# A change to a kernel

A Trainium2 kernel in Tile for eight cores. Each change is traced through the code before it is run; then its result is given, and at the end why.

## The reference

~~~python
import numpy as np
import jax
import jax.numpy as jnp
def _softmax(x, axis=-1):
    return jax.nn.softmax(x, axis=axis)
def _gelu(x):
    return jax.nn.gelu(x, approximate=True)
def _silu(x):
    return jax.nn.silu(x)
def _sigmoid(x):
    return jax.nn.sigmoid(x)
def _layernorm(x, axis=-1, eps=1e-05):
    m = jnp.mean(x, axis=axis, keepdims=True)
    v = jnp.var(x, axis=axis, keepdims=True)
    return (x - m) / jnp.sqrt(v + eps)
def _scatter_add(tgt, idx, src, axis=0):
    return tgt.at[idx].add(src)
def _segment_sum(src, seg, n):
    return jax.ops.segment_sum(src, seg, n)
kernel_name = 'mk_seq_postln_d1_jaxref_r8_7f47a7'
def setup_float32(seed: int=0):
    np.random.seed(seed)
    _w = jnp.asarray
    def _L0_attn_setup():
        import jax, jax.numpy as jnp
        import numpy as np
        import math
        D_MODEL, HEADS, KQ = (128, 16, 64)
        B, S = (4, 256)
        key = jax.random.key(0)
        k0, k1, k2, k3, k4 = jax.random.split(key, 5)
        scale = D_MODEL ** (-0.5)
        return {'x_BSE': jax.random.normal(k0, (B, S, D_MODEL), dtype=jnp.float32), 'w_q': jax.random.normal(k1, (D_MODEL, HEADS, KQ), dtype=jnp.float32) * scale, 'w_k': jax.random.normal(k2, (D_MODEL, HEADS, KQ), dtype=jnp.float32) * scale, 'w_v': jax.random.normal(k3, (D_MODEL, HEADS, KQ), dtype=jnp.float32) * scale, 'w_o': jax.random.normal(k4, (D_MODEL, HEADS, KQ), dtype=jnp.float32) * scale}
    _L0_attn_in = _L0_attn_setup()
    def _L0_ffn_setup():
        import jax, jax.numpy as jnp
        import numpy as np
        D_MODEL = 128
        EXPANSION = 4
        D_HIDDEN = D_MODEL * EXPANSION
        NUM_STAGES = int(np.log2(D_HIDDEN))
        def butterfly(y, weights, dim):
            lead = y.shape[:-1]
            for stage in range(weights.shape[0]):
                s = 2 ** stage
                nb = dim // (2 * s)
                yr = y.reshape(*lead, nb, 2, s)
                a = yr[..., 0, :]
                b = yr[..., 1, :]
                w = weights[stage].reshape(nb, s, 2, 2)
                na = w[..., 0, 0] * a + w[..., 0, 1] * b
                nb2 = w[..., 1, 0] * a + w[..., 1, 1] * b
                y = jnp.stack([na, nb2], axis=-2).reshape(*lead, dim)
            return y
        key = jax.random.key(0)
        ks = jax.random.split(key, 6)
        B, S = (4, 256)
        x = jax.random.normal(ks[0], (B, S, D_MODEL), jnp.float32)
        W_exp = jax.random.normal(ks[1], (D_MODEL, D_HIDDEN), jnp.float32) * 0.02
        b_exp = jnp.zeros((D_HIDDEN,), jnp.float32)
        up_weights = jax.random.normal(ks[2], (NUM_STAGES, D_HIDDEN // 2, 2, 2), jnp.float32) * 0.02
        up_bias = jnp.zeros((D_HIDDEN,), jnp.float32)
        down_weights = jax.random.normal(ks[3], (NUM_STAGES, D_HIDDEN // 2, 2, 2), jnp.float32) * 0.02
        W_con = jax.random.normal(ks[4], (D_HIDDEN, D_MODEL), jnp.float32) * 0.02
        b_con = jnp.zeros((D_MODEL,), jnp.float32)
        down_bias = jnp.zeros((D_MODEL,), jnp.float32)
        return dict(x=x, W_exp=W_exp, b_exp=b_exp, up_weights=up_weights, up_bias=up_bias, down_weights=down_weights, W_con=W_con, b_con=b_con, down_bias=down_bias)
    _L0_ffn_in = _L0_ffn_setup()
    _d = {'L0_attn_x_BSE': _L0_attn_in['x_BSE'], 'L0_attn_w_q': _L0_attn_in['w_q'], 'L0_attn_w_k': _L0_attn_in['w_k'], 'L0_attn_w_v': _L0_attn_in['w_v'], 'L0_attn_w_o': _L0_attn_in['w_o'], 'L0_ffn_W_exp': _L0_ffn_in['W_exp'], 'L0_ffn_b_exp': _L0_ffn_in['b_exp'], 'L0_ffn_up_weights': _L0_ffn_in['up_weights'], 'L0_ffn_up_bias': _L0_ffn_in['up_bias'], 'L0_ffn_down_weights': _L0_ffn_in['down_weights'], 'L0_ffn_W_con': _L0_ffn_in['W_con'], 'L0_ffn_b_con': _L0_ffn_in['b_con'], 'L0_ffn_down_bias': _L0_ffn_in['down_bias']}
    _x0 = _d['L0_attn_x_BSE']
    _d['L0_attn_x_BSE'] = jax.random.normal(jax.random.fold_in(jax.random.key(0), 1), (4, 1024, 128), dtype=_x0.dtype)
    del _x0
    return _d
def reference_float32(L0_attn_x_BSE, L0_attn_w_q, L0_attn_w_k, L0_attn_w_v, L0_attn_w_o, L0_ffn_W_exp, L0_ffn_b_exp, L0_ffn_up_weights, L0_ffn_up_bias, L0_ffn_down_weights, L0_ffn_W_con, L0_ffn_b_con, L0_ffn_down_bias):
    def _L0_attn_ref(x_BSE, w_q, w_k, w_v, w_o):
        import jax, jax.numpy as jnp
        import numpy as np
        import math
        D_MODEL, HEADS, KQ = (128, 16, 64)
        B, S = (4, 256)
        q_BSHK = jnp.einsum('BSE,EHK->BSHK', x_BSE, w_q)
        k_BMHK = jnp.einsum('BSE,EHK->BSHK', x_BSE, w_k)
        v_BMHK = jnp.einsum('BSE,EHK->BSHK', x_BSE, w_v)
        Kq = q_BSHK.shape[-1]
        logits_BSHM = jnp.einsum('BSHK,BMHK->BSHM', q_BSHK, k_BMHK) / math.sqrt(Kq)
        Sdim = logits_BSHM.shape[1]
        qpos = jnp.arange(Sdim)[:, None]
        mpos = jnp.arange(Sdim)[None, :]
        mask = jnp.where(qpos >= mpos, 0.0, -jnp.inf)[None, :, None, :]
        probs_BSHM = jax.nn.softmax(logits_BSHM + mask, axis=3)
        out_BSHK = jnp.einsum('BSHM,BMHK->BSHK', probs_BSHM, v_BMHK)
        return jnp.einsum('BSHK,EHK->BSE', out_BSHK, w_o)
    def _L0_ffn_ref(x, W_exp, b_exp, up_weights, up_bias, down_weights, W_con, b_con, down_bias):
        import jax, jax.numpy as jnp
        import numpy as np
        D_MODEL = 128
        EXPANSION = 4
        D_HIDDEN = D_MODEL * EXPANSION
        NUM_STAGES = int(np.log2(D_HIDDEN))
        def butterfly(y, weights, dim):
            lead = y.shape[:-1]
            for stage in range(weights.shape[0]):
                s = 2 ** stage
                nb = dim // (2 * s)
                yr = y.reshape(*lead, nb, 2, s)
                a = yr[..., 0, :]
                b = yr[..., 1, :]
                w = weights[stage].reshape(nb, s, 2, 2)
                na = w[..., 0, 0] * a + w[..., 0, 1] * b
                nb2 = w[..., 1, 0] * a + w[..., 1, 1] * b
                y = jnp.stack([na, nb2], axis=-2).reshape(*lead, dim)
            return y
        h = jnp.einsum('bsd,dh->bsh', x, W_exp) + b_exp
        h = butterfly(h, up_weights, D_HIDDEN)
        h = jax.nn.gelu(h + up_bias, approximate=False)
        h = butterfly(h, down_weights, D_HIDDEN)
        y = jnp.einsum('bsh,hd->bsd', h, W_con) + b_con
        return y + down_bias
    x = L0_attn_x_BSE
    x = _layernorm(x + _L0_attn_ref(x, L0_attn_w_q, L0_attn_w_k, L0_attn_w_v, L0_attn_w_o), axis=-1)
    x = _layernorm(x + _L0_ffn_ref(x, L0_ffn_W_exp, L0_ffn_b_exp, L0_ffn_up_weights, L0_ffn_up_bias, L0_ffn_down_weights, L0_ffn_W_con, L0_ffn_b_con, L0_ffn_down_bias), axis=-1)
    return x
_drawn_inputs = setup_float32
def setup_float32(seed=0):
    import zlib
    import numpy as np
    out = dict(_drawn_inputs(seed))
    spreads = {'L0_ffn_b_exp': (0.0, 0.1),
     'L0_ffn_up_bias': (0.0, 0.1),
     'L0_ffn_b_con': (0.0, 0.1),
     'L0_ffn_down_bias': (0.0, 0.1)}
    factors = {}
    for name, (base, spread) in spreads.items():
        noise = np.random.default_rng([zlib.crc32(name.encode()), seed]).standard_normal(out[name].shape)
        drawn = base * np.exp(spread * noise) if base else spread * noise
        out[name] = jnp.asarray(drawn.astype(out[name].dtype))
    for name, factor in factors.items():
        out[name] = (out[name] * factor).astype(out[name].dtype)
    return out
def setup_inputs():
    return {k: jnp.asarray(v).astype(jnp.bfloat16) for k, v in setup_float32(0).items()}
def reference(**inputs):
    out = reference_float32(**{k: v.astype(jnp.float32) for k, v in inputs.items()})
    return jax.tree.map(lambda v: v.astype(jnp.bfloat16), out)
~~~

## The kernel

This version passes the check below.

~~~python
from contextlib import ExitStack
import concourse.bass as bass
from concourse import mybir
from concourse.masks import make_identity
BF = mybir.dt.bfloat16
F32 = mybir.dt.float32
I32 = mybir.dt.int32
ALU = mybir.AluOpType
ACT = mybir.ActivationFunctionType
AX = mybir.AxisListType
PSUM = bass.MemoryType.PSUM
EPS = 1e-5
RG = [list(range(8))]
def input_shard_spec():
    return {
        "L0_attn_x_BSE": (("core_a", "core_b"), None, None),
        "L0_attn_w_q": (None, "hbm", None),
        "L0_attn_w_k": (None, "hbm", None),
        "L0_attn_w_v": (None, "hbm", None),
        "L0_attn_w_o": (None, "hbm", None),
    }
def kernel(tc, ins, outs):
    nc = tc.nc
    out = outs[0]
    x = ins["L0_attn_x_BSE"]
    with ExitStack() as es:
        cst = es.enter_context(tc.tile_pool(name="cst", bufs=1))
        wrk = es.enter_context(tc.tile_pool(name="wrk", bufs=3))
        ptp = es.enter_context(tc.tile_pool(name="ptp", bufs=6))
        sps = es.enter_context(tc.tile_pool(name="sps", bufs=2, space=PSUM))
        ops = es.enter_context(tc.tile_pool(name="ops", bufs=2, space=PSUM))
        mps = es.enter_context(tc.tile_pool(name="mps", bufs=2, space=PSUM))
        def misc(name="misc", dt=F32):
            return mps.tile([128, 512] if dt == F32 else [128, 1024], dt, name=name, tag="misc")
        ident = cst.tile([128, 128], BF, name="ident")
        make_identity(nc, ident[:])
        xk = cst.tile([128, 8, 128], BF, name="xk")
        wq = cst.tile([128, 512], BF, name="wq")
        wk = cst.tile([128, 512], BF, name="wk")
        wv = cst.tile([128, 512], BF, name="wv")
        wo = cst.tile([128, 512], BF, name="wo")
        def load_heads(eng, dst, key):
            eng.dma_start(out=dst[:], in_=ins[key][:, :, :].rearrange("e h k -> e (h k)"))
        nc.sync.dma_start(out=xk[:, 0:2, :], in_=x[0, 0:256, :].rearrange("(j p) d -> p j d", p=128))
        load_heads(nc.scalar, wk, "L0_attn_w_k")
        load_heads(nc.sync, wq, "L0_attn_w_q")
        load_heads(nc.scalar, wv, "L0_attn_w_v")
        nc.sync.dma_start(out=xk[:, 2:8, :], in_=x[0, 256:1024, :].rearrange("(j p) d -> p j d", p=128))
        load_heads(nc.sync, wo, "L0_attn_w_o")
        pid = nc.partition_id()
        par = pid % 2
        chunk = pid // 2
        other = chunk * 2 + (1 - par)
        nc.scalar.preload_act_table(ACT.Exp)
        wz = cst.tile([128, 128], BF, name="wz")
        nc.vector.memset(wz[:], 0.0)
        va = cst.tile([128, 8, 8, 65], BF, name="va")
        nc.gpsimd.memset(va[:, :, :, 64:65], 1.0)
        bw = [ins["L0_ffn_up_weights"], ins["L0_ffn_down_weights"]]
        wst = [cst.tile([128, 2, 2 ** s * 4], BF, name=f"wst{s}") for s in range(7)]
        for s in range(7):
            r = 2 ** s
            n = 64 // r
            for side in range(2):
                src = bw[side][s, bass.ds(chunk * 64, 64), :, :].rearrange("(n w) a b -> n (w a b)", w=r)
                nc.sync.dma_start(out=wst[s][:, side, :], in_=src.unsqueeze(1).to_broadcast([n, 2 * r, 4 * r]))
        w7 = cst.tile([128, 2, 2, 4], BF, name="w7")
        w8 = cst.tile([128, 2, 2, 4], BF, name="w8")
        for side in range(2):
            nc.sync.dma_start(out=w7[:, side, :, :], in_=bw[side][7, :, :, :].rearrange("(n p) a b -> p n (a b)", p=128))
            nc.sync.dma_start(out=w8[:, side, :, :], in_=bw[side][8, :, :, :].rearrange("(n p) a b -> p n (a b)", p=128))
        wexp = cst.tile([128, 128], BF, name="wexp")
        nc.sync.dma_start(out=wexp[:], in_=ins["L0_ffn_W_exp"][:, bass.ds(chunk * 128, 128)])
        wcon = cst.tile([128, 4, 128], BF, name="wcon")
        nc.sync.dma_start(out=wcon[:], in_=ins["L0_ffn_W_con"][:, :].rearrange("(c p) d -> p c d", p=128))
        bexp = cst.tile([128, 1], BF, name="bexp")
        upb = cst.tile([128, 4], BF, name="upb")
        brow = cst.tile([2, 128], BF, name="brow")
        with nc.allow_non_contiguous_dma(reason="small bias columns"):
            nc.sync.dma_start(out=bexp[:], in_=ins["L0_ffn_b_exp"][bass.ds(chunk * 128, 128)].rearrange("(p o) -> p o", o=1))
            nc.sync.dma_start(out=upb[:], in_=ins["L0_ffn_up_bias"][:].rearrange("(c p) -> p c", p=128))
        nc.sync.dma_start(out=brow[0:1, :], in_=ins["L0_ffn_b_con"][:].rearrange("(o d) -> o d", o=1))
        nc.sync.dma_start(out=brow[1:2, :], in_=ins["L0_ffn_down_bias"][:].rearrange("(o d) -> o d", o=1))
        hident = cst.tile([128, 128], BF, name="hident")
        nc.gpsimd.tensor_scalar(out=hident[:], in0=ident[:], scalar1=0.5, scalar2=None, op0=ALU.mult)
        nhalf = cst.tile([128, 4], F32, name="nhalf")
        nc.gpsimd.memset(nhalf[:], -0.5)
        ones2 = cst.tile([2, 128], BF, name="ones2")
        nc.gpsimd.memset(ones2[:], 1.0)
        xT = cst.tile([128, 1024], BF, name="xT")
        qT = cst.tile([128, 4, 1024], BF, name="qT")
        kT = cst.tile([128, 4, 1024], BF, name="kT")
        def evac(eng, dst, src):
            if eng == "a":
                nc.scalar.copy(dst, src)
            else:
                nc.vector.tensor_copy(dst, src)
        def proj_x(t, eng):
            ps = misc("xtp", BF)
            for b in range(2):
                nc.tensor.transpose(ps[:, b * 128:(b + 1) * 128], xk[:, 2 * t + b, :], ident[:])
            evac(eng, xT[:, 256 * t:256 * t + 256], ps[:, 0:256])
        def proj_qk(t, w, dst, hp0, n, eng):
            ps = misc("qkp")
            for i in range(n):
                hp = hp0 + i
                nc.tensor.matmul(ps[:, i * 256:(i + 1) * 256], lhsT=w[:, hp * 128:(hp + 1) * 128], rhs=xT[:, 256 * t:256 * t + 256], start=True, stop=True)
            evac(eng, dst[:, hp0:hp0 + n, 256 * t:256 * t + 256], ps[:, 0:n * 256].rearrange("p (n q) -> p n q", n=n))
        def proj_v(j, eng):
            ps = misc("vp")
            nc.tensor.matmul(ps[:], lhsT=xT[:, j * 128:(j + 1) * 128], rhs=wv[:], start=True, stop=True)
            evac(eng, va[:, j, :, 0:64], ps[:].rearrange("p (h k) -> p h k", h=8))
        woT = cst.tile([128, 4, 128], BF, name="woT")
        def proj_wo():
            ps = misc("wop", BF)
            for c in range(4):
                nc.tensor.transpose(ps[:, c * 128:(c + 1) * 128], wo[:, c * 128:(c + 1) * 128], ident[:])
            nc.vector.tensor_copy(woT[:].rearrange("p a b -> p (a b)"), ps[:, 0:512])
        def projections(t):
            e = "v"
            return [
                lambda: proj_x(t, e),
                lambda: proj_qk(t, wq, qT, 0, 2, e),
                lambda: proj_qk(t, wk, kT, 0, 2, e),
                lambda: proj_v(2 * t, e),
                lambda: proj_v(2 * t + 1, e),
                lambda: proj_qk(t, wq, qT, 2, 2, e),
                lambda: proj_qk(t, wk, kT, 2, 2, e),
            ]
        class Unit:
            pass
        units = []
        for t in range(4):
            for hp in range(4):
                order = list(range(t))
                order.insert(0 if t == 1 and hp == 3 else min(t, 1), None)
                for k, jp in enumerate(order):
                    u = Unit()
                    u.t, u.hp, u.jp = t, hp, jp
                    u.diag = jp is None
                    u.first = k == 0
                    u.last = k == t
                    units.append(u)
        def s_mm(u):
            t, hp = u.t, u.hp
            ps = sps.tile([128, 2, 512], F32, name="s", tag="s")
            p = ptp.tile([128, 2, 512], BF, name="pt", tag="pt")
            def mm(dst, hh, j, q0, n):
                r0 = hh * 64
                nc.tensor.matmul(dst, lhsT=kT[r0:r0 + 64, hp, j * 128:(j + 1) * 128], rhs=qT[r0:r0 + 64, hp, q0:q0 + n], start=True, stop=True, skip_group_check=True)
            if u.diag:
                for hh in range(2):
                    mm(ps[:, hh, 0:256], hh, 2 * t, 256 * t, 256)
                for hh in range(2):
                    mm(ps[:, hh, 256:384], hh, 2 * t + 1, 256 * t + 128, 128)
                nc.scalar.activation(p[:, :, 0:384], ps[:, :, 0:384], ACT.Exp, scale=0.125)
                pm = p[:].rearrange("p h (b q) -> p h b q", q=128)[:, :, 0::2, :]
                nc.gpsimd.affine_select(out=pm, in_=pm, pattern=[[0, 2], [0, 2], [1, 128]], compare_op=ALU.is_ge, fill=0.0, base=0, channel_multiplier=-1)
            else:
                for b in range(2):
                    for hh in range(2):
                        mm(ps[:, hh, b * 256:(b + 1) * 256], hh, 2 * u.jp + b, 256 * t, 256)
                nc.scalar.activation(p[:], ps[:], ACT.Exp, scale=0.125)
            u.p = p
        rall = [cst.tile([128, 4, 2, 2], F32, name=f"rall{t}") for t in range(4)]
        ot = [cst.tile([128, 4, 256], BF, name=f"ot{t}") for t in range(2)]
        obox = {}
        def av_mm(u):
            t, hp = u.t, u.hp
            if u.first:
                obox[(t, hp)] = ops.tile([128, 2, 2, 65], F32, name="o", tag="o")
            o = obox[(t, hp)]
            blocks = []
            for hh in range(2):
                if u.diag:
                    blocks += [(0, hh, 2 * t, 0), (1, hh, 2 * t, 128), (1, hh, 2 * t + 1, 256)]
                else:
                    blocks += [(qt, hh, 2 * u.jp + b, b * 256 + qt * 128) for b in range(2) for qt in range(2)]
            for i, (qt, hh, j, c0) in enumerate(blocks):
                nc.tensor.matmul(o[:, qt, hh, :], lhsT=u.p[:, hh, c0:c0 + 128], rhs=va[:, j, 2 * hp + hh, :], start=(u.first and i == 0), stop=u.last, skip_group_check=True)
            if u.last:
                r = rall[t][:, hp, :, :]
                nc.vector.reciprocal(r, o[:, :, :, 64])
                on = wrk.tile([128, 2, 2, 64], BF, name="on", tag="on")
                nc.vector.tensor_tensor(out=on[:], in0=o[:, :, :, 0:64], in1=r.unsqueeze(3).to_broadcast([128, 2, 2, 64]), op=ALU.mult)
                u.on = on
        def o_transpose(u):
            ps = misc("otp", BF)
            for qt in range(2):
                nc.tensor.transpose(ps[:, qt * 128:(qt + 1) * 128], u.on[:, qt, :, :].rearrange("p h k -> p (h k)"), ident[:])
            nc.vector.tensor_copy(ot[u.t % 2][:, u.hp, :], ps[:, 0:256])
        ysend = [cst.tile([128, 130], BF, name=f"ysend{t}") for t in range(4)]
        yrecv = [cst.tile([128, 8, 130], BF, name=f"yrecv{t}") for t in range(4)]
        yown = [cst.tile([128, 128], F32, name=f"yown{t}") for t in range(4)]
        pre = [cst.tile([128, 128], F32, name=f"pre{t}") for t in range(4)]
        x1T = cst.tile([128, 512], BF, name="x1T")
        of = [cst.tile([128, 128], BF, name=f"of{t}") for t in range(4)]
        for t in range(4):
            nc.gpsimd.memset(ysend[t][:, 128:130], 0.0)
        fm = cst.tile([128, 4], BF, name="fm")
        onec = cst.tile([128, 1], BF, name="onec")
        nc.gpsimd.memset(onec[:], 1.0)
        wsend = cst.tile([128, 260], BF, name="wsend")
        nc.gpsimd.memset(wsend[:], 0.0)
        wall = cst.tile([128, 8, 260], BF, name="wall")
        every = [cst.tile([128, 8, 128], BF, name=f"every{t}") for t in range(4)]
        def ln_stats(srcs):
            n = len(srcs)
            st = wrk.tile([128, n, 6], F32, name="st", tag=f"st{n}")
            mv = wrk.tile([128, n, 2], F32, name="mv", tag=f"mv{n}")
            rs = wrk.tile([128, n], F32, name="rs", tag=f"rs{n}")
            for i in range(n):
                nc.vector.bn_stats(out=st[:, i, :], in_=srcs[i])
            for i in range(n):
                nc.vector.bn_aggr(out=mv[:, i, :], in_=st[:, i, :])
            ve = wrk.tile([128, n], F32, name="ve", tag=f"ve{n}")
            nc.vector.tensor_scalar_add(ve[:], mv[:, :, 1], EPS)
            nc.gpsimd.tensor_tensor(rs[:], ve[:], nhalf[:, 0:n], op=ALU.pow)
            return srcs, mv, rs
        def ln_apply(a, dsts):
            srcs, mv, rs = a
            for i in range(len(srcs)):
                nc.vector.tensor_scalar(out=dsts[i], in0=srcs[i], scalar1=mv[:, i, 0:1], scalar2=rs[:, i:i + 1], op0=ALU.subtract, op1=ALU.mult)
        with tc.collective(replica_groups=RG, shared_outs=[wall[:]] + [b[:] for b in yrecv] + [e[:] for e in every], sems=9) as cc:
            def bcast(dst, src, k):
                inc = cc.remote_dma_broadcast_einops(dst[:], src[:], remote_sem=cc.sems[k], repeat="R p f -> S p R f")
                cc.wait_inc(cc.sems[k], inc, acquire=[dst[:]])
            def y_mm(y, t, hp):
                for qt in range(2):
                    yq = y[:, qt * 128:(qt + 1) * 128]
                    if hp is None:
                        lh = xT[:, 256 * t:256 * t + 256].rearrange("p (q two) -> p two q", two=2)[:, qt, :]
                        nc.tensor.matmul(yq, lhsT=lh, rhs=hident[:], start=(qt == 0), stop=False, skip_group_check=True)
                    else:
                        lh = ot[t % 2][:, hp, :].rearrange("p (q two) -> p two q", two=2)[:, qt, :]
                        nc.tensor.matmul(yq, lhsT=lh, rhs=woT[:, hp, :], start=False, stop=(hp == 3), skip_group_check=True)
            def finish_t(t):
                y = misc("y")
                y_mm(y, t, None)
                for hp in range(4):
                    y_mm(y, t, hp)
                flags_t(t)
                send_t(t, y)
                nc.vector.tensor_copy(yown[t][:], y[:, bass.ds(par * 128, 128)])
            def flags_t(t):
                rf = rall[t][:].rearrange("p a b c -> p (a b c)")
                g1 = wrk.tile([128, 16], F32, name="g1", tag="g1")
                g2 = wrk.tile([128, 16], F32, name="g2", tag="g2")
                nc.vector.tensor_scalar(out=g1[:], in0=rf, scalar1=1e-30, scalar2=None, op0=ALU.is_ge)
                nc.vector.scalar_tensor_tensor(out=g2[:], in0=rf, scalar=1e30, in1=g1[:], op0=ALU.is_le, op1=ALU.mult)
                nc.vector.tensor_reduce(out=ysend[t][:, 128:129], in_=g2[:], axis=AX.X, op=ALU.min)
            def send_t(t, y):
                nc.vector.tensor_copy(ysend[t][:, 0:128], y[:, bass.ds((1 - par) * 128, 128)])
                bcast(yrecv[t], ysend[t], t)
            def recv_t(t):
                nc.vector.tensor_tensor(out=pre[t][:], in0=yown[t][:], in1=yrecv[t][:, bass.ds(other, 1), 0:128].rearrange("p o d -> p (o d)"), op=ALU.add)
                nc.vector.tensor_reduce(out=fm[:, t:t + 1], in_=yrecv[t][:, :, 128], axis=AX.X, op=ALU.min)
            n1 = {}
            def norm1_stats(t):
                n1[t] = ln_stats([pre[t][:]])
            def norm1_apply(t):
                x1b = wrk.tile([128, 128], BF, name="x1b", tag="x1b")
                ln_apply(n1[t], [x1b[:]])
                n1[t] = x1b
            def norm1_tr(t):
                ps = misc("x1p", BF)
                nc.tensor.transpose(ps[:, 0:128], n1[t][:], ident[:])
                nc.vector.tensor_copy(x1T[:, t * 128:(t + 1) * 128], ps[:, 0:128])
            kk = cst.tile([128, 2, 2, 2, 2, 2], F32, name="kk")
            prep = {}
            def ffn_prep_pool():
                eng = nc.gpsimd
                m1 = cst.tile([128, 7], F32, name="m1")
                m0 = cst.tile([128, 7], F32, name="m0")
                idx = cst.tile([128, 1], I32, name="idx")
                nc.gpsimd.iota(idx[:], pattern=[[0, 1]], base=0, channel_multiplier=1)
                ib = cst.tile([128, 7], I32, name="ib")
                for s in range(7):
                    nc.vector.tensor_scalar(out=ib[:, s:s + 1], in0=idx[:], scalar1=s, scalar2=1, op0=ALU.logical_shift_right, op1=ALU.bitwise_and)
                nc.vector.tensor_copy(m1[:], ib[:])
                nc.vector.tensor_scalar(out=m0[:], in0=m1[:], scalar1=-1.0, scalar2=1.0, op0=ALU.mult, op1=ALU.add)
                yield
                tcur = None
                for s in range(7):
                    r = 2 ** s
                    w4 = wst[s][:].rearrange("p a (w o i) -> p a o w i", o=2, i=2)
                    sel = cst.tile([128, 2, 2, r], F32, name=f"sel{s}")
                    sel1 = cst.tile([128, 2, 2, r], F32, name=f"selb{s}")
                    eng.tensor_scalar(out=sel[:], in0=w4[:, :, :, :, 0], scalar1=m0[:, s:s + 1], scalar2=None, op0=ALU.mult)
                    if s > 4:
                        yield
                    eng.tensor_scalar(out=sel1[:], in0=w4[:, :, :, :, 1], scalar1=m1[:, s:s + 1], scalar2=None, op0=ALU.mult)
                    if s > 2:
                        yield
                    eng.tensor_tensor(sel[:], sel[:], sel1[:], op=ALU.add)
                    if s > 5:
                        yield
                    if tcur is None:
                        tcur = sel[:].rearrange("p a o w -> p a (o w)")
                    else:
                        tn = cst.tile([128, 2, 2, r], BF if s == 6 else F32, name=f"tn{s}")
                        for o in range(2):
                            eng.tensor_tensor(tn[:, :, o, :], tcur, sel[:, :, o, :], op=ALU.mult)
                        tcur = tn[:].rearrange("p a o w -> p a (o w)")
                    yield
                prep["M"] = tcur
            wet = cst.tile([128, 129], BF, name="wet")
            kc = cst.tile([128, 4], F32, name="kc")
            xa = cst.tile([128, 128], F32, name="xa")
            xb = cst.tile([128, 128], BF, name="xb")
            mT = cst.tile([128, 128], BF, name="mT")
            def ffn_kk():
                for side in range(2):
                    for o8 in range(2):
                        a7 = w7[:, side, :, :].rearrange("p i8 (o7 i7) -> p o7 i8 i7", o7=2)
                        a8 = w8[:, side, :, o8 * 2:o8 * 2 + 2].unsqueeze(3).to_broadcast([128, 2, 2, 2])
                        nc.vector.tensor_tensor(out=kk[:, side, o8, :, :, :], in0=a7, in1=a8, op=ALU.mult)
                kv = kk[:].rearrange("p a b c d e -> p a (b c) (d e)")
                nc.vector.tensor_copy(kc[:].unsqueeze(2), kv[:, 1, :, bass.ds(chunk, 1)])
            def ffn_wet():
                ps = misc("wet", BF)
                nc.tensor.transpose(ps[:, 0:128], wexp[:], ident[:])
                nc.vector.tensor_copy(wet[:, 0:128], ps[:, 0:128])
                nc.vector.tensor_copy(wet[:, 128:129], bexp[:])
            def ffn_x(co):
                if co == 0:
                    nc.vector.tensor_scalar(out=xa[:], in0=wcon[:, 0, :], scalar1=kc[:, 0:1], scalar2=None, op0=ALU.mult)
                else:
                    dst = xb if co == 3 else xa
                    nc.vector.scalar_tensor_tensor(out=dst[:], in0=wcon[:, co, :], scalar=kc[:, co:co + 1], in1=xa[:], op0=ALU.mult, op1=ALU.add)
            def ffn_mT():
                ps = misc("mTp", BF)
                nc.tensor.transpose(ps[:, 0:128], prep["M"][:, 1, :], ident[:])
                nc.vector.tensor_copy(mT[:], ps[:, 0:128])
            def ffn_prep_send():
                ps = misc("yp")
                nc.tensor.matmul(ps[:, 0:129], lhsT=prep["M"][:, 0, :], rhs=wet[:], start=True, stop=True, skip_group_check=True)
                nc.tensor.matmul(ps[:, 130:258], lhsT=mT[:], rhs=xb[:], start=True, stop=True, skip_group_check=True)
                nc.vector.tensor_copy(wsend[:, 0:129], ps[:, 0:129])
                nc.vector.tensor_copy(wsend[:, 130:258], ps[:, 130:258])
                bcast(wall, wsend, 4)
            wup = cst.tile([128, 512], BF, name="wup")
            bup = cst.tile([128, 4], F32, name="bup")
            dg = cst.tile([128, 16, 128], BF, name="dg")
            def ffn_prep_dg(co):
                kv = kk[:].rearrange("p a b c d e -> p a (b c) (d e)")
                for ci in range(4):
                    nc.vector.tensor_scalar(out=dg[:, co * 4 + ci, :], in0=ident[:], scalar1=kv[:, 0, co, ci:ci + 1], scalar2=None, op0=ALU.mult)
            def ffn_prep_all():
                kv = kk[:].rearrange("p a b c d e -> p a (b c) (d e)")
                wpair = wall[:].rearrange("p (c two) f -> p c two f", two=2)[:, :, 0, :]
                ps = misc("wupp")
                for co in range(4):
                    for ci in range(4):
                        nc.tensor.matmul(ps[:, co * 128:(co + 1) * 128], lhsT=wall[:, 2 * ci, 0:128], rhs=dg[:, co * 4 + ci, :], start=(ci == 0), stop=(ci == 3))
                nc.vector.tensor_copy(wup[:], ps[:])
                tb = cst.tile([128, 4, 4], F32, name="tb")
                nc.vector.tensor_tensor(out=tb[:], in0=kv[:, 0, :, :], in1=wpair[:, :, 128].unsqueeze(1).to_broadcast([128, 4, 4]), op=ALU.mult)
                tb2 = cst.tile([128, 4], F32, name="tb2")
                nc.vector.reduce_sum(out=tb2[:], in_=tb[:], axis=AX.X)
                nc.vector.tensor_tensor(out=bup[:], in0=tb2[:], in1=upb[:], op=ALU.add)
            def up(b0, b1, ps_list, x1):
                for b in range(b0, b1):
                    nc.tensor.matmul(ps_list[b - b0], lhsT=wup[:, b * 128:(b + 1) * 128], rhs=x1, start=True, stop=True, skip_group_check=True)
            def gelu(g, ps_list):
                for b in range(4):
                    nc.scalar.activation(g[:, b, :], ps_list[b], ACT.Gelu, bias=bup[:, b:b + 1])
            def down(z, g, i, t):
                nc.tensor.matmul(z, lhsT=ones2[:], rhs=brow[:], start=True, stop=False, skip_group_check=True)
                nc.tensor.matmul(z, lhsT=x1T[:, t * 128:(t + 1) * 128], rhs=ident[:], start=False, stop=False, skip_group_check=True)
                for b in range(4):
                    nc.tensor.matmul(z, lhsT=g[:, b, i * 128:(i + 1) * 128], rhs=wall[:, 2 * b, 130:258], start=False, stop=(b == 3), skip_group_check=True)
            def ship(ts):
                for t in ts:
                    bcast(every[t], of[t], 5 + t)
                for t in ts:
                    ov = out[:, :, :].rearrange("b (t p two) d -> t p b (two d)", t=4, two=2)
                    nc.sync.dma_start(out=ov[t], in_=every[t][:].rearrange("p (b two) d -> p b (two d)", two=2))
            events = {}
            def later(step, *fs):
                events.setdefault(step, []).extend(fs)
            def warm(n):
                for _ in range(n):
                    nc.tensor.matmul(wps[:, 0, 0:128], lhsT=wz[:], rhs=wz[:], start=True, stop=True, skip_group_check=True)
            LAG = 3
            ENG = {mybir.EngineType.PE, mybir.EngineType.Activation, mybir.EngineType.DVE, mybir.EngineType.Pool}
            with tc.manual_schedule(engines=ENG):
                wps = sps.tile([128, 2, 512], F32, name="s", tag="s")
                warm(16)
                proj_x(0, "v")
                warm(4)
                proj_qk(0, wk, kT, 0, 1, "v")
                proj_qk(0, wq, qT, 0, 1, "a")
                warm(4)
                A, V = "a", "v"
                later(0, lambda: proj_qk(0, wq, qT, 1, 1, A), lambda: proj_qk(0, wk, kT, 1, 1, V), lambda: proj_v(0, V))
                later(1, lambda: proj_qk(0, wq, qT, 2, 2, A), lambda: proj_qk(0, wk, kT, 2, 2, V), lambda: proj_v(1, V))
                later(2, lambda: proj_x(1, V))
                later(3, lambda: proj_qk(1, wq, qT, 0, 2, A), lambda: proj_qk(1, wk, kT, 0, 2, V))
                later(4, lambda: proj_v(2, V))
                later(5, lambda: proj_v(3, A), lambda: proj_qk(1, wq, qT, 2, 2, V))
                later(6, lambda: proj_qk(1, wk, kT, 2, 2, A))
                later(7, proj_wo)
                later(8, lambda: proj_x(2, V))
                later(9, lambda: proj_qk(2, wq, qT, 0, 2, A))
                later(10, lambda: proj_qk(2, wk, kT, 0, 2, V))
                later(11, lambda: proj_v(4, A))
                later(12, lambda: proj_v(5, V))
                later(14, lambda: proj_qk(2, wq, qT, 2, 2, V))
                later(15, lambda: proj_qk(2, wk, kT, 2, 2, V))
                later(17, lambda: proj_x(3, V))
                later(18, lambda: proj_qk(3, wq, qT, 0, 2, V))
                later(19, lambda: proj_qk(3, wk, kT, 0, 2, V))
                later(20, lambda: proj_v(6, V))
                later(21, lambda: proj_v(7, V))
                later(23, lambda: proj_qk(3, wq, qT, 2, 2, V))
                later(25, lambda: proj_qk(3, wk, kT, 2, 2, V))
                gen = ffn_prep_pool()
                for k in range(24):
                    later(1 + k, lambda: next(gen, None))
                later(16, ffn_kk)
                later(18, ffn_wet)
                for co in range(4):
                    later(19 + co, lambda co=co: ffn_x(co))
                later(25, ffn_mT)
                later(27, ffn_prep_send)
                for co in range(4):
                    later(28 + co, lambda co=co: ffn_prep_dg(co))
                later(34, ffn_prep_all)
                stage_last = {0: 3, 1: 11, 2: 23, 3: 39}
                for t in range(3):
                    f = stage_last[t] + LAG + 2
                    later(f, lambda t=t: finish_t(t))
                    later(f + 5, lambda t=t: recv_t(t), lambda t=t: norm1_stats(t))
                    later(f + 7, lambda t=t: norm1_apply(t))
                    later(f + 8, lambda t=t: norm1_tr(t))
                for i in range(len(units)):
                    s_mm(units[i])
                    if i >= LAG:
                        av_mm(units[i - LAG])
                    for f in events.pop(i, []):
                        f()
                    if i >= LAG + 1 and units[i - LAG - 1].last:
                        o_transpose(units[i - LAG - 1])
                assert not events, sorted(events)
                g012 = cst.tile([128, 4, 384], BF, name="g012")
                g3 = cst.tile([128, 4, 128], BF, name="g3")
                n = len(units)
                av_mm(units[n - 3])
                s1 = sps.tile([128, 2, 512], F32, name="s", tag="s")
                nc.scalar.preload_act_table(ACT.Gelu)
                up(0, 2, [s1[:, 0, 0:384], s1[:, 1, 0:384]], x1T[:, 0:384])
                av_mm(units[n - 2])
                y = misc("y")
                y_mm(y, 3, None)
                for hp in range(3):
                    y_mm(y, 3, hp)
                av_mm(units[n - 1])
                s2 = sps.tile([128, 2, 512], F32, name="s", tag="s")
                up(2, 4, [s2[:, 0, 0:384], s2[:, 1, 0:384]], x1T[:, 0:384])
                gelu(g012, [s1[:, 0, 0:384], s1[:, 1, 0:384], s2[:, 0, 0:384], s2[:, 1, 0:384]])
                o_transpose(units[n - 1])
                flags_t(3)
                y_mm(y, 3, 3)
                send_t(3, y)
                nc.scalar.copy(yown[3][:], y[:, bass.ds(par * 128, 128)])
                recv_t(3)
                norm1_stats(3)
            with tc.manual_schedule(engines=ENG):
                s3 = sps.tile([128, 2, 512], F32, name="s", tag="s")
                z = misc("z")
                norm1_apply(3)
                down(z[:, 0:128], g012, 0, 0)
                norm1_tr(3)
                down(z[:, 128:256], g012, 1, 1)
                p3 = [s3[:, b // 2, (b % 2) * 128:(b % 2) * 128 + 128] for b in range(4)]
                up(0, 4, p3, x1T[:, 384:512])
                gelu(g3, p3)
                down(z[:, 256:384], g012, 2, 2)
                a2 = ln_stats([z[:, t * 128:(t + 1) * 128] for t in range(3)])
                z3 = misc("z")
                down(z3[:, 0:128], g3, 0, 3)
                ln_apply(a2, [of[t][:] for t in range(3)])
                a3 = ln_stats([z3[:, 0:128]])
                ship([0, 1, 2])
                ln_apply(a3, [of[3][:]])
                ship([3])
~~~

## The check

Each version is built for the chip and then run in the instruction-level simulator with its race detector on. The run must end, and the outputs must be finite and agree with the reference within bounds. A version can fail by a data race, a semaphore race, a deadlock, NaN or inf, wrong values, a read of memory that it has not written, or a refusal by the build. The simulator fills memory that was never written with NaN and refuses most reads of bytes that still belong to an earlier tile. Tile gives a tile its slot at its first write; tiles of one tag take their slots in the order in which the code first writes them, while other ready work may be reordered; a deadlock over slots is found when the kernel is built. The race detector takes semaphore waits and drains, with what follows from them, as order. Queue order serves between TensorE's matmuls and transposes, except in the row-tile case below; on another engine it does not order a compute instruction's write after an earlier compute instruction's read, whatever the distance. It also counts as data races, when nothing orders them, two engines on one PSUM bank and 32-partition quadrant, reads included; two matmuls from different row tiles of one tiling mode into one bank and quadrant; and two Pool instructions in which different Q7 cores both read or both write the same 16 partitions, the cores being counted from each operand's start partition. A wait on an engine's compute instruction covers its earlier compute instructions. Most reads of SBUF or PSUM bytes last written under another tensor's name are refused, padding included.

## Change 1, to the kernel above

~~~diff
--- before.py
+++ after.py
@@ -31,7 +31,10 @@
         ops = es.enter_context(tc.tile_pool(name="ops", bufs=2, space=PSUM))
         mps = es.enter_context(tc.tile_pool(name="mps", bufs=2, space=PSUM))
         def misc(name="misc", dt=F32):
-            return mps.tile([128, 512] if dt == F32 else [128, 1024], dt, name=name, tag="misc")
+            nmisc[0] += 1
+            early = nmisc[0] <= 14 and nmisc[0] % 2 == 0
+            return (ops if early else mps).tile([128, 512] if dt == F32 else [128, 1024], dt, name=name, tag="o" if early else "misc")
+        nmisc = [0]
         ident = cst.tile([128, 128], BF, name="ident")
         make_identity(nc, ident[:])
         xk = cst.tile([128, 8, 128], BF, name="xk")
@@ -168,8 +171,8 @@
         def av_mm(u):
             t, hp = u.t, u.hp
             if u.first:
-                obox[(t, hp)] = ops.tile([128, 2, 2, 65], F32, name="o", tag="o")
-            o = obox[(t, hp)]
+                obox[(t, hp)] = ops.tile([128, 512], F32, name="o", tag="o")
+            o = obox[(t, hp)][:, 0:260].rearrange("p (a b c) -> p a b c", a=2, b=2)
             blocks = []
             for hh in range(2):
                 if u.diag:
@@ -386,15 +389,16 @@
             ENG = {mybir.EngineType.PE, mybir.EngineType.Activation, mybir.EngineType.DVE, mybir.EngineType.Pool}
             with tc.manual_schedule(engines=ENG):
                 wps = sps.tile([128, 2, 512], F32, name="s", tag="s")
-                warm(16)
-                proj_x(0, "v")
+                A, V = "a", "v"
+                warm(14)
+                proj_x(0, V)
                 warm(4)
-                proj_qk(0, wk, kT, 0, 1, "v")
-                proj_qk(0, wq, qT, 0, 1, "a")
-                warm(4)
-                A, V = "a", "v"
-                later(0, lambda: proj_qk(0, wq, qT, 1, 1, A), lambda: proj_qk(0, wk, kT, 1, 1, V), lambda: proj_v(0, V))
-                later(1, lambda: proj_qk(0, wq, qT, 2, 2, A), lambda: proj_qk(0, wk, kT, 2, 2, V), lambda: proj_v(1, V))
+                proj_qk(0, wk, kT, 0, 1, V)
+                proj_qk(0, wq, qT, 0, 1, A)
+                proj_qk(0, wq, qT, 1, 1, A)
+                proj_qk(0, wk, kT, 1, 1, V)
+                later(0, lambda: proj_qk(0, wq, qT, 2, 2, A), lambda: proj_qk(0, wk, kT, 2, 2, V))
+                later(1, lambda: proj_v(0, V), lambda: proj_v(1, V))
                 later(2, lambda: proj_x(1, V))
                 later(3, lambda: proj_qk(1, wq, qT, 0, 2, A), lambda: proj_qk(1, wk, kT, 0, 2, V))
                 later(4, lambda: proj_v(2, V))
@@ -429,10 +433,10 @@
                 later(34, ffn_prep_all)
                 stage_last = {0: 3, 1: 11, 2: 23, 3: 39}
                 for t in range(3):
-                    f = stage_last[t] + LAG + 2
+                    f = stage_last[t] + LAG + 3
                     later(f, lambda t=t: finish_t(t))
-                    later(f + 5, lambda t=t: recv_t(t), lambda t=t: norm1_stats(t))
-                    later(f + 7, lambda t=t: norm1_apply(t))
+                    later(f + 4, lambda t=t: recv_t(t), lambda t=t: norm1_stats(t))
+                    later(f + 6, lambda t=t: norm1_apply(t))
                     later(f + 8, lambda t=t: norm1_tr(t))
                 for i in range(len(units)):
                     s_mm(units[i])
@@ -440,8 +444,8 @@
                         av_mm(units[i - LAG])
                     for f in events.pop(i, []):
                         f()
-                    if i >= LAG + 1 and units[i - LAG - 1].last:
-                        o_transpose(units[i - LAG - 1])
+                    if i >= LAG + 2 and units[i - LAG - 2].last:
+                        o_transpose(units[i - LAG - 2])
                 assert not events, sorted(events)
                 g012 = cst.tile([128, 4, 384], BF, name="g012")
                 g3 = cst.tile([128, 4, 128], BF, name="g3")
@@ -450,6 +454,7 @@
                 s1 = sps.tile([128, 2, 512], F32, name="s", tag="s")
                 nc.scalar.preload_act_table(ACT.Gelu)
                 up(0, 2, [s1[:, 0, 0:384], s1[:, 1, 0:384]], x1T[:, 0:384])
+                o_transpose(units[n - 5])
                 av_mm(units[n - 2])
                 y = misc("y")
                 y_mm(y, 3, None)
~~~

### Trace

1. The hunks, in order.
- `misc`: counts its calls in `nmisc`. Even calls up to 14 draw from pool `ops`, tag "o"; the others stay in `mps`, tag "misc".
- `av_mm`: the "o" tile becomes [128, 512] F32, and `o` is a view of columns 0:260.
- Prologue: `warm(16)` becomes 14 and the last `warm(4)` goes. The hp 1 q/k projections move ahead of the loop, hp 2 and 3 to step 0, and `proj_v(0)`, `proj_v(1)` to step 1.
- Events: `finish_t` moves from `LAG + 2` to `LAG + 3`. With the new f, `recv_t` falls on the same step as before, `norm1_apply` too, and `norm1_tr` one later.
- Loop: `o_transpose` runs one step later, on `units[i - LAG - 2]`.
- Tail: adds `o_transpose(units[n - 5])`.

2. PSUM space. `sps` has 2 slots of 2*512*4 = 4096 bytes, so 4 banks. `ops` has 2 slots; the largest tile of tag "o" is 512*4 = 2048 bytes, or 1024 bf16 = 2048 bytes, so 2 banks. `mps` has 2 banks. The total is 8 of 8. The old 1040-byte tile was padded to a bank already, so nothing grows.

3. Which calls go to `ops`? In code order: 1 `proj_x(0)`; 2 wk hp0 (ops); 3 wq hp0; 4 wq hp1 (ops); 5 wk hp1; step 0: 6 wq hp2-3 (ops), 7 wk hp2-3; step 1: 8 `proj_v(0)` (ops), 9 `proj_v(1)`; step 2: 10 `proj_x(1)` (ops, bf16); step 3: 11 wq, 12 wk (ops); step 4: 13 `proj_v(2)`; step 5: 14 `proj_v(3)` (ops), 15 wq. The next call, the `otp` of unit 0 at the end of step 5, is number 16 and goes to `mps`. `nmisc = [0]` runs before any call, so the closure finds it.

4. Can tag "o" deadlock with its two slots? First writes run: calls 2, 4, 6, 8, 10, o of unit 0 (step 3), call 12, o of unit 1 (step 4), o of unit 2 (step 5), call 14, o of unit 3 (step 6). Every misc tile is evacuated inside its own function. Units 0 to 3 have t = 0, so `u.first` and `u.last` both hold and the o tile is read out in the same `av_mm`. Each slot's last reader therefore precedes, in code order, the write that reuses it. From unit 4 on (step 7) only o tiles use the tag, each group contiguous. With every compute engine in code order, no cycle forms.

5. Do stale written-bits corrupt an o tile placed over a projection? `start=(u.first and i == 0)` makes the group's first matmul clear the bits. The Trainium skill's PSUM page states that this clears the whole 2 KiB bank over the quadrants written; the output has 128 partitions, so all four. The other matmuls of the group find clear bits and overwrite their own columns, and later ones add. What call 10's transpose or call 12's matmul left does not count. In the opposite direction, call 14 follows o tiles with `start=True`, one matmul over all 512 columns. Call 12 uses two matmuls on disjoint columns, each start and stop, with no accumulation to lose.

6. Are unwritten or foreign columns read? The view is `[:, 0:260].rearrange("p (a b c) -> p a b c", a=2, b=2)`, so c = 65 and the strides match the old tile. A diagonal unit writes qt 0 and 1 for both hh; a non-diagonal one writes all four (qt, hh) pairs. The reads `o[:, :, :, 64]` and `0:64` lie within these. Columns 260:512 are never read. `proj_qk` with n=1 writes and reads 256 columns; `proj_x` writes and reads 0:256 of the bf16 tile. Closed.

7. Bank conflicts: ACT evacuates calls 4, 6 and 14 in `ops`, DVE the others there. Does PE write a bank under such a read? A reused slot waits for the release of its tile, which depends on all accessors, and two live tiles never share a bank. All PE writers in `ops` use 128 contraction rows, so the half-array row tiles of `s_mm` never enter these banks. `s_mm` keeps hh in separate banks of `sps`, as the unaltered lines show.

8. Data before use in the prologue. `s_mm(0)` reads hp 0, written before the loop. `s_mm(1)` at step 1 reads hp 1, now before the loop too. `s_mm(2)` at step 2 reads hp 2, and `s_mm(3)` hp 3, both from step 0. `av_mm(units[0])` at step 3 reads `va[:, 0]` and `va[:, 1]` from step 1, and column 64 from the early memset. `s_mm(4)` at step 4 (t=1) reads `xT` of step 2 through the q of step 3. All hold. `wps` gets its last write in `warm(4)`, before the third "s" tile is first written at step 1, so its slot returns.

9. The `on` tiles: 3 slots, one more step alive. For t=0 they are written at steps 3, 4, 5, 6 and transposed at the ends of steps 5, 6, 7, 8. The fourth, at step 6, needs the first's slot, freed by the transpose at the end of step 5, which precedes it. Exactly three are alive at the peak, so this fits with nothing spare. Last units for t=1 are 5, 7, 9, 11 and for t=2 14, 17, 20, 23, spaced further apart.

10. Does `finish_t` still follow its transposes? Events run before `o_transpose` in a step.
- t=0: unit 3 is transposed at step 8; finish at 9.
- t=1: unit 11 at step 16; finish at 17.
- t=2: unit 23 at step 28; finish at 29.

Each comes one step earlier, as needed. Reuse of `ot[0]` by t=2 starts with unit 14 at step 19, after the finish at 9; `ot[1]` by t=3 starts with unit 27 at step 32, after 17. `rall[t]` is complete from the `av_mm` at steps 6, 14 and 26.

11. Later events: `recv_t` at 13, 21, 33; `norm1_apply` at 15, 23, 35; `norm1_tr` at 17, 25, 37. All are at most 39, so `assert not events` holds. The x1b and statistics tags have 3 slots and at most one or two live. At step 17 the order is `proj_x(3)`, one generator step, `norm1_tr(0)`, `finish_t(1)`; each misc tile is closed on the spot. Sends keep the order t=0, t=1, weights at 27, t=2 at 29, and `ffn_prep_all` stays at 34, so each receive still follows its send on every core. Semaphores stay one per transfer.

12. Tail: the loop at i=39 reaches units[34], so unit 35 (t=3, hp=2, last) would be missed. The added `o_transpose(units[n - 5])` with n=40 is unit 35, whose `on` was written by `av_mm` at step 38. Unit 31 went at step 36. `y_mm(y, 3, 2)` comes after the added line, so `ot[1][:, 2, :]` is fresh. Unit 39 is transposed before `y_mm(y, 3, 3)`. In tag "misc" the added tile is freed by its copy before y needs more; then y, otp, z, x1p, z3 follow in the old relative order. `up` reads `x1T[:, 0:384]`, complete since step 37.

13. Weighing: no fault is found. The riskiest new access is the o group landing in a bank that projections used, and `start=(u.first and i == 0)` closes it; the three `on` slots are tight but met. What remains is builder behaviour over mixed shapes in tag "o", and the size rule (largest tile of the tag) covers that. The forecast is a pass.

Verdict before the run: it passes the check (chance of passing: 88 in 100).

### Result

The version passed the check.

## Why change 1 passed

A near version gave wrong values:

~~~text
AssertionError: relative error 1.035689e-01 > 2e-2
assert 0.10356892513299204 < 0.02
~~~

From that version to this one:

~~~diff
--- before.py
+++ after.py
@@ -455,4 +455,5 @@
                 nc.scalar.preload_act_table(ACT.Gelu)
                 up(0, 2, [s1[:, 0, 0:384], s1[:, 1, 0:384]], x1T[:, 0:384])
+                o_transpose(units[n - 5])
                 av_mm(units[n - 2])
                 y = misc("y")
~~~

The place most exposed is the drain of the transposes after the loop. The changed loop runs `o_transpose(units[i - LAG - 2])`, so at the last trip, i = 39, it reaches units[34]. For t = 3 the units are 24 to 39, and the last ones per hp are 27, 31, 35 and 39. Unit 35 (hp 2) is therefore left over, and the tail's `o_transpose(units[n - 1])` serves only unit 39. The added `o_transpose(units[n - 5])` serves unit 35, after its `on` was written by `av_mm` at step 38 and before `y_mm(y, 3, hp)` reads `ot[1][:, 2, :]`.

The near version differs by that one line. Without it `ot[1][:, 2, :]` still holds unit 9's output, t = 1 and hp 2. Those bytes are written, finite and under the same tile name, so neither the NaN fill nor the foreign-tile check objects. The t = 3 sum takes another block's heads, and the message reports `relative error 1.035689e-01 > 2e-2`. In the earlier kernel the loop used `LAG + 1`, so i = 39 reached units[35].

The deciding rule comes from the code: a longer pipeline lag needs one more drain step. The shared "o" banks are safe because `start=(u.first and i == 0)` clears the bank's written-bits before each group, as the Trainium skill's PSUM page states.

The trace in hindsight. The forecast was right. Step 12 decided it: it counted that i = 39 stops at units[34] and named unit 35 as the one that "would be missed", which the near version's wrong values bear out. The slots, banks, steps and last units in steps 2 to 12 recount correctly. One slip in step 1: "`proj_v(0)`, `proj_v(1)` to step 1"; `proj_v(1)` stood at step 1 already, and only `proj_v(0)` moved, from step 0. Step 4's "Every misc tile is evacuated inside its own function" is too wide: it holds for every call placed in `ops`, but the tail's `y`, `z` and `z3` are written and read across several functions; they stay in tag "misc", so the answer for tag "o" stands. Step 13 named the shared "o" bank as the riskiest access, while the near version broke at the drain. The pass settles step 13's doubt over mixed shapes under tag "o" for build and simulator; a chip run is not run.

To carry over. When a software-pipelined loop gains a step of lag, count the last trip by hand and check that every leftover item is drained before its reader, since a persistent buffer reused by parity will supply stale finite data without any memory error.
